# Moving the attention row normalisation from VectorE to ScalarE and GpSimd, with a deeper output ring and shared scratch memory

A Trainium2 kernel in raw Bass, reviewed for correctness before it was run.

## The reference

~~~python
import numpy as np
import jax
import jax.numpy as jnp
def _softmax(x, axis=-1):
    return jax.nn.softmax(x, axis=axis)
def _gelu(x):
    return jax.nn.gelu(x, approximate=True)
def _silu(x):
    return jax.nn.silu(x)
def _sigmoid(x):
    return jax.nn.sigmoid(x)
def _layernorm(x, axis=-1, eps=1e-05):
    m = jnp.mean(x, axis=axis, keepdims=True)
    v = jnp.var(x, axis=axis, keepdims=True)
    return (x - m) / jnp.sqrt(v + eps)
def _scatter_add(tgt, idx, src, axis=0):
    return tgt.at[idx].add(src)
def _segment_sum(src, seg, n):
    return jax.ops.segment_sum(src, seg, n)
kernel_name = 'mk_prb_d1_jaxref_r4_e87aea'
def setup_inputs(seed: int=0):
    np.random.seed(seed)
    _w = jnp.asarray
    def _L0_attn_setup():
        import jax, jax.numpy as jnp
        import numpy as np
        B, S, D = (2, 512, 256)
        H = 16
        DK = 256
        DV = 256
        EPS = 1e-05
        key = jax.random.key(seed)
        k1, k2, k3, k4 = jax.random.split(key, 4)
        x = jax.random.normal(k1, (B, S, D), dtype=jnp.float32)
        Wq = jax.random.normal(k2, (DK, D), dtype=jnp.float32) * 0.02
        Wk = jax.random.normal(k3, (DK, D), dtype=jnp.float32) * 0.02
        Wv = jax.random.normal(k4, (DV, D), dtype=jnp.float32) * 0.02
        return {'x': x, 'Wq': Wq, 'Wk': Wk, 'Wv': Wv}
    _L0_attn_in = _L0_attn_setup()
    def _L0_ffn_setup():
        import jax, jax.numpy as jnp
        import numpy as np
        D_MODEL = 256
        HIDDEN = 1024
        NUM_EXPERTS = 8
        TOP_K = 2
        key = jax.random.key(seed)
        k_x, k_g, k_in, k_out = jax.random.split(key, 4)
        bound_in = 1.0 / HIDDEN
        bound_out = 1.0 / D_MODEL
        x = jax.random.normal(k_x, (2, 512, D_MODEL), dtype=jnp.float32)
        w_gate = jax.random.uniform(k_g, (NUM_EXPERTS, D_MODEL), dtype=jnp.float32, minval=-D_MODEL ** (-0.5), maxval=D_MODEL ** (-0.5))
        w_in = jax.random.uniform(k_in, (NUM_EXPERTS, HIDDEN, D_MODEL), dtype=jnp.float32, minval=-bound_in, maxval=bound_in)
        w_out = jax.random.uniform(k_out, (NUM_EXPERTS, D_MODEL, HIDDEN), dtype=jnp.float32, minval=-bound_out, maxval=bound_out)
        return {'x': x, 'w_gate': w_gate, 'w_in': w_in, 'w_out': w_out}
    _L0_ffn_in = _L0_ffn_setup()
    _d = {'L0_attn_x': _L0_attn_in['x'], 'L0_attn_Wq': _L0_attn_in['Wq'], 'L0_attn_Wk': _L0_attn_in['Wk'], 'L0_attn_Wv': _L0_attn_in['Wv'], 'L0_ffn_w_gate': _L0_ffn_in['w_gate'], 'L0_ffn_w_in': _L0_ffn_in['w_in'], 'L0_ffn_w_out': _L0_ffn_in['w_out']}
    _x0 = _d['L0_attn_x']
    _d['L0_attn_x'] = jax.random.normal(jax.random.fold_in(jax.random.key(seed), 1), (4, 1024, 256), dtype=_x0.dtype)
    del _x0
    return _d
def reference(L0_attn_x, L0_attn_Wq, L0_attn_Wk, L0_attn_Wv, L0_ffn_w_gate, L0_ffn_w_in, L0_ffn_w_out):
    def _L0_attn_ref(x, Wq, Wk, Wv):
        import jax, jax.numpy as jnp
        import numpy as np
        B, S, D = (2, 512, 256)
        H = 16
        DK = 256
        DV = 256
        EPS = 1e-05
        b, s, d = x.shape
        dkh = DK // H
        dvh = DV // H
        Q = (x @ Wq.T).reshape(H, b, s, dkh)
        K = (x @ Wk.T).reshape(H, b, s, dkh)
        V = (x @ Wv.T).reshape(H, b, s, dvh)
        scores = jnp.einsum('hbqd,hbkd->hbqk', Q, K)
        atten = jax.nn.softmax(scores, axis=-1)
        out = jnp.einsum('hbqk,hbkd->hbqd', atten, V).reshape(b, s, -1)
        y = out + x
        mu = jnp.mean(y, axis=(1, 2), keepdims=True)
        var = jnp.var(y, axis=(1, 2), keepdims=True)
        return (y - mu) / jnp.sqrt(var + EPS)
    def _L0_ffn_ref(x, w_gate, w_in, w_out):
        import jax, jax.numpy as jnp
        import numpy as np
        D_MODEL = 256
        HIDDEN = 1024
        NUM_EXPERTS = 8
        TOP_K = 2
        B, S, D = x.shape
        E = w_in.shape[0]
        xt = x.reshape(-1, D)
        logits = (xt @ w_gate.T).astype(jnp.float32)
        top_logits, top_idx = jax.lax.top_k(logits, TOP_K)
        top_gates = jax.nn.softmax(top_logits, axis=-1).astype(x.dtype)
        gates = (jax.nn.one_hot(top_idx, E, dtype=x.dtype) * top_gates[..., None]).sum(axis=1)
        y = jnp.zeros_like(xt)
        for e in range(E):
            h = xt @ w_in[e].T
            y = y + gates[:, e:e + 1] * (h @ w_out[e].T)
        return y.reshape(B, S, D)
    x = L0_attn_x
    xn = _layernorm(x, axis=-1)
    x = x + _L0_attn_ref(xn, L0_attn_Wq, L0_attn_Wk, L0_attn_Wv) + _L0_ffn_ref(xn, L0_ffn_w_gate, L0_ffn_w_in, L0_ffn_w_out)
    return x
_drawn_inputs = setup_inputs
def setup_inputs(seed=0):
    import zlib
    import numpy as np
    out = dict(_drawn_inputs(seed))
    spreads = {}
    factors = {'L0_attn_Wq': 8.0,
     'L0_attn_Wk': 8.0,
     'L0_attn_Wv': 8.0,
     'L0_ffn_w_gate': 22.411,
     'L0_ffn_w_in': 8.0,
     'L0_ffn_w_out': 8.0}
    for name, (base, spread) in spreads.items():
        noise = np.random.default_rng([zlib.crc32(name.encode()), seed]).standard_normal(out[name].shape)
        drawn = base * np.exp(spread * noise) if base else spread * noise
        out[name] = jnp.asarray(drawn.astype(out[name].dtype))
    for name, factor in factors.items():
        out[name] = (out[name] * factor).astype(out[name].dtype)
    return out
~~~

## The kernel before

This version passed the check below.

Parts that the change does not touch are left out, as marked.

~~~python
import concourse.bass as bass
from concourse import mybir
from contextlib import ExitStack
FP32 = mybir.dt.float32
FP32R = mybir.dt.float32r
BF16 = mybir.dt.bfloat16
ALU = mybir.AluOpType
ACT = mybir.ActivationFunctionType
AX = mybir.AxisListType
P = 128
EPS = 1e-5
BIG = 3e38
def attention_and_experts(nc, x, wq_t, wk_t, wv_t, wg_t, w_in, w_out_t, out):
    BATCH, S, D = x.shape
    T = BATCH * S
    NT = T // P
    KT = D // P
    HEADS = 16
    DH = D // HEADS
    NB = HEADS * BATCH
    TB = T // NB
    G = D // DH
    POS = TB * G
    NKT = POS // P
    HALF = POS // 2
    TC = 4
    CH = TC * P
    NC = T // CH
    BC = CH // TB
    E, HID, _ = w_in.shape
    HU = HID // 2 // P
    VW = DH + 1
    TERMS = 3
    FR = DH * TERMS
    SR = FR + 2
    ROWS = P // 2
    SLOTS = 4
    TPB = NT // BATCH
    EARLY = BATCH - 1
    LAG = 2
    AHEAD = 8
    PAIR = 2
    SETS = 3
    BY_VECTOR = E // 4
    x_v = x.rearrange("a (t p) d -> p (a t) d", p=P)
    out_v = out.rearrange("a (t p) d -> p (a t) d", p=P)
    qk_d = nc.dram_tensor("qk_d", [G, 2, 2, DH, T], FP32, kind="Internal").ap()
    feat_d = nc.dram_tensor("feat_d", [NB, 2, 2, DH, POS], FP32, kind="Internal").ap()
    v_d = nc.dram_tensor("v_d", [T, 2, NKT * VW], FP32, kind="Internal").ap()
    ctx = ExitStack()
    with ctx:
        def sb(name, shape, dt=FP32):
            return ctx.enter_context(nc.sbuf_tensor(name, shape, dt))
        def sem(name, n=None):
            if n is None:
                return ctx.enter_context(nc.semaphore(name))
            return [ctx.enter_context(nc.semaphore(f"{name}{i}")) for i in range(n)]
# ... lines 58 to 60 left out
        mtl = sb("mtl", [P, KT, E, D], FP32R)
        wqkh = sb("wqkh", [P, 2, KT, D], FP32R)
        wqkl = sb("wqkl", [P, 2, KT, D], FP32R)
        wvgh = sb("wvgh", [P, KT, D + E], FP32R)
        wvgl = sb("wvgl", [P, KT, D + E], FP32R)
        ident = sb("ident", [P, P])
        onesm = sb("onesm", [P, P])
        xth = sb("xth", [P, SETS, KT, CH], FP32R)
        xtl = sb("xtl", [P, SETS, KT, CH], FP32R)
        stage = sb("stage", [P, 2, 2 * KT, CH])
        wqk = stage[:, 1, 0:2].rearrange("p k t -> p (k t)").rearrange("p (f k d) -> p f k d", f=2, k=KT)
        wvg = stage[:, 1, 2:4].rearrange("p k t -> p (k t)")[:, 0:KT * (D + E)].rearrange("p (k o) -> p k o", k=KT)
        vstage = sb("vstage", [P, TC, 2, NKT, VW])
# ... lines 74 to 76 left out
        var = sb("var", [P, TC])
        veps = sb("veps", [P, TC])
        rstd = sb("rstd", [P, TC])
        mhalf = sb("mhalf", [P, 8])
        epst = sb("epst", [P, 8])
        zero = sb("zero", [P, 8])
        lg = sb("lg", [P, NT, E])
        rank = sb("rank", [P, E])
        picks = sb("picks", [P, 4, NT, E])
        eq, oh1, oh2, lm = (picks[:, i] for i in range(4))
        gates = sb("gates", [P, NT, E])
        top1 = sb("top1", [P, NT])
        top2 = sb("top2", [P, NT])
        first = sb("first", [P, NT])
        gap = sb("gap", [P, NT])
        ex = sb("ex", [P, NT])
        gs = sb("gs", [P, NT])
        g1 = sb("g1", [P, NT])
        g2 = sb("g2", [P, NT])
        wp = sb("wp", [P, 4, POS])
        scaled_by = wp[:, 0:2, :].rearrange("p s (e d) -> p s e d", d=D)
        vsum = wp[:, 2, 0:2 * D].rearrange("p (s d) -> p s d", s=2)
        late_scaled = stage[:, 0].rearrange("p k t -> p (k t)").rearrange("p (s e d) -> p s e d", s=2, d=D)
        late_vsum = stage[:, 1, 0].rearrange("p (s d) -> p s d", s=2)
        outs = [stage[:, i // 2, 2 * (i % 2):2 * (i % 2) + 2].rearrange("p k (t d) -> p (k t) d", d=D) for i in range(4)]
# ... lines 102 to 107 left out
        WS = len(win)
        vb = sb("vb", [P, 2, NKT, VW])
        weights = [picks[:].rearrange("p i t e -> p (i t e)"), vstage[:].rearrange("p t o k v -> p (t o k v)")[:, 0:POS]]
        weights += [wp[:, i, :] for i in (3, 0, 1, 2)]
        negm = sb("negm", [P, 2, NKT])
        mpart = sb("mpart", [P, 2, 2, NKT], FP32R)
        ot = sb("ot", [P, 6, 2, TB])
        rden = sb("rden", [P, 4, 4])
        att = sb("att", [P, D])
        ystat = sb("ystat", [P, NT, 6])
        bmv = sb("bmv", [P, BATCH, 2])
        dev2 = sb("dev2", [P, BATCH])
        bmean = sb("bmean", [P, BATCH, 2])
        bvar = sb("bvar", [P, BATCH])
        brstd = sb("brstd", [P, BATCH])
        bshift = sb("bshift", [P, BATCH])
        ps = ctx.enter_context(nc.psum_tensor("ps", [P, 8, 512], FP32))
        XT_BANK = (0, 1)
        PROJECT_BANK = (2, 3)
        M_BANK = ((4, 5), (6, 7))
        MAX_BANK = (0, 2)
        ST_BANK = (4, 5, 7)
        Y_BANK = (4, 5, 7, 6)
        PV_BANK = 6
        MEAN_BANK = (1, 3)
# ... lines 133 to 175 left out
        turn_ready = sem("turn_ready")
        turn_done = sem("turn_done")
        msplit = sem("msplit")
        mt_ready = sem("mt_ready")
        mrow_in = sem("mrow_in", SLOTS)
        rden_done = sem("rden_done")
        y_done = sem("y_done")
        ystat_done = sem("ystat_done")
        fin_d = sem("fin_d")
        fin_pe = sem("fin_pe")
        fin_pool = sem("fin_pool")
        zd_done = sem("zd_done")
        z_done = sem("z_done")
        o_done = sem("o_done")
        o_out = sem("o_out", 4)
# ... lines 191 to 201 left out
                    max_turn[n + 2, qt] = next_turn()
                if n == 0 and qt == 2:
                    first_turn[1] = next_turn()
                if qt == 2 * LAG - 1 and n % 2 == 1 and n > 1:
                    row_turn[(n - 3) // 2] = next_turn()
        row_turn[NB // 2 - 1] = next_turn()
        def sums_of(t):
            late = t >= NT - 2 * TC
            return (late_scaled if late else scaled_by)[:, t % 2], (late_vsum if late else vsum)[:, t % 2]
        def y_bank_of(t, j):
            return Y_BANK[j] if t < NT - 1 else PV_BANK
        def feature_loads(n):
            for half in range(2):
# ... lines 215 to 220 left out
                yield kf, slice(first + 2 * DH, first + FR), slice(0, HALF), feat_d[n, 1, 0, :, keys]
        def value_loads(n, par):
            for o in range(2):
                yield (vb[o * TB:(o + 1) * TB, par].rearrange("p k v -> p (k v)"),
# ... lines 225 to 229 left out
        def _(sp):
            def load_x(c):
                sp.dma_start(acc[:, TC * c:TC * (c + 1), :], x_v[:, TC * c:TC * (c + 1), :]).then_inc(x_in[c], 16)
            def load_weights(e, s):
                i = 2 * e + s
                slot, earlier = i % WS, i - WS
                if earlier >= 0:
                    sp.wait_ge(*((m_ready, KT * (earlier // 2 + 1)) if earlier % 2 else (half_done, earlier // 2 + 1)))
                rows = slice(e * HID + s * HU * P, e * HID + (s + 1) * HU * P)
                for half, w in ((win, w_in), (wout, w_out_t)):
                    sp.dma_start(half[slot], w.rearrange("e h d -> (e h) d")[rows, :]
                                 .rearrange("(p h) d -> p h d", h=HU)).then_inc(w_in_s[slot], 16)
            def qk_out(c):
                for o in range(2 * KT):
                    for half, done in enumerate((qk_hi, qk_lo)):
                        sp.wait_ge(done, 4 * c + o + 1)
                        sp.dma_start(qk_d[o % 2 * G // 2:(o % 2 + 1) * G // 2, o // 2, half, :, c * CH:(c + 1) * CH],
                                     stage[:, half, o, :]).then_inc(qk_stored, 16)
            def regroup(n):
                c = n // BC
                if n % BC == 0:
                    sp.wait_ge(qk_stored, 128 * (c + 1))
                sp.dma_start(feat_d[n].rearrange("f h d (g t) -> (f h d) g t", t=TB),
                             qk_d[:, :, :, :, n * TB:(n + 1) * TB].rearrange("g f h d t -> (f h d) g t")
# ... lines 254 to 256 left out
            for dst, w in ((wvg[:, :, 0:D], wv_t), (wvg[:, :, D:D + E], wg_t), (wqk[:, 0], wq_t), (wqk[:, 1], wk_t)):
                sp.dma_start(dst, w.rearrange("(k p) o -> p k o", p=P)).then_inc(w_small, 16)
            load_weights(0, 1)
            for e in range(1, E):
# ... lines 261 to 264 left out
                if e == E // 2:
                    qk_out(0)
            sp.wait_ge(m_ready, KT * (E - 2))
            for c in range(NC // 2, NC):
                load_x(c)
            qk_out(1)
            def features(n):
                slot = n % SLOTS
                for dst, rows, columns, source in feature_loads(n):
                    sp.dma_start(dst[rows, slot, columns].bitcast(FP32), source).then_inc(feat_in[slot], 16)
            def values(n):
                par = n % 2
                for dst, source in value_loads(n, par):
                    sp.dma_start(dst, source).then_inc(vb_in[par], 16)
            def max_rows(n):
                slot, par = n % SLOTS, n % 2
                if n < 2:
                    sp.wait_ge(turn_done, first_turn[n] + 1)
                else:
                    sp.wait_ge(pv_evac, n - 1)
                for half in range(2):
                    first = half * ROWS + FR
                    sp.dma_start(qf[first:first + 2, slot, :].bitcast(FP32), ot[0:2 * NKT, 4:6, par, :]
                                 ).then_inc(mrow_in[slot], 16)
            for n in range(AHEAD):
                regroup(n)
            sp.wait_ge(att_const, 2)
            sp.wait_ge(m_ready, KT * E)
            for n in range(SLOTS):
                sp.wait_ge(regrouped[n % AHEAD], 16 * (n // AHEAD + 1))
                features(n)
            for c in range(PAIR, NC):
                qk_out(c)
            sp.wait_ge(v_stored, 16 * NC)
            values(0)
            max_rows(0)
            for n in range(NB - 1):
                max_rows(n + 1)
                if n:
                    sp.wait_ge(pv_done, NKT * n)
                values(n + 1)
                if n + AHEAD < NB:
                    regroup(n + AHEAD)
                if n + SLOTS < NB:
                    for half in range(2):
                        sp.wait_ge(st_ready[half], NKT * (n + 1))
                    sp.wait_ge(regrouped[(n + SLOTS) % AHEAD], 16 * ((n + SLOTS) // AHEAD + 1))
                    features(n + SLOTS)
            pieces = [(c, c % 4, 0, TC) for c in range(EARLY * NC // BATCH)]
            pieces += [(c, c % 4, h * TC // 2, TC // 2) for c in range(EARLY * NC // BATCH, NC) for h in range(2)]
            for i, (c, p, t, n) in enumerate(pieces):
                sp.wait_ge(o_done, i + 1)
                sp.dma_start(out_v[:, TC * c + t:TC * c + t + n, :], outs[p][:, t:t + n]).then_inc(o_out[p], 16)
            for p in range(4):
                sp.wait_ge(o_out[p], 16 * sum(slot == p for _, slot, _, _ in pieces))
        @block.gpsimd
        def _(pool):
            nc.gpsimd.memset(ident[:], 0.0).then_inc(const_step, 1)
            nc.gpsimd.memset(onesm[:], 1.0 / P).then_inc(const_step, 1)
            for value, tile in ((-0.5, mhalf), (EPS, epst), (0.0, zero)):
                nc.gpsimd.memset(tile[:], value).then_inc(const_step, 1)
            for e in range(E):
                nc.gpsimd.memset(rank[:, e:e + 1], float(E - e)).then_inc(const_step, 1)
            pool.wait_ge(const_step, 5 + E)
            nc.gpsimd.affine_select(out=ident[:], in_=ident[:], compare_op=ALU.not_equal, fill=1.0,
                                    base=0, pattern=[[-1, P]], channel_multiplier=1).then_inc(const_step, 1)
            nc.gpsimd.memset(kf[:].bitcast(FP32), 1.0).then_inc(att_const, 1)
            def scale_of_chunk(c):
                pool.wait_ge(mv_done, 2 * (c + 1))
                nc.gpsimd.tensor_tensor(veps[:], var[:], epst[:, 0:TC], ALU.add).then_inc(veps_done, 1)
                pool.wait_ge(veps_done, c + 1)
                nc.gpsimd.tensor_tensor(rstd[:], veps[:], mhalf[:, 0:TC], ALU.pow).then_inc(rstd_done, 1)
            for c in range(NC // 2):
                scale_of_chunk(c)
            def add_scaled(t):
                tile = acc[:, bass.ds(t, 1), :].rearrange("p o d -> p (o d)")
                scaled, total = sums_of(t)
                for j in range(E // 2 - BY_VECTOR):
                    pool.wait_ge(ff_scaled[j], 2 * (t + 1))
                nc.gpsimd.tensor_tensor(scaled[:, 0:2], scaled[:, 0:2], scaled[:, 2:4], ALU.add).then_inc(ff_step, 1)
                pool.wait_ge(ff_step, 3 * t + 1)
                nc.gpsimd.tensor_tensor(scaled[:, 0], scaled[:, 0], scaled[:, 1], ALU.add).then_inc(ff_step, 1)
                for j in range(BY_VECTOR):
                    pool.wait_ge(ff_added[j], 2 * (t + 1))
                pool.wait_ge(ff_step, 3 * t + 2)
                nc.gpsimd.tensor_tensor(total, total, scaled[:, 0], ALU.add).then_inc(ff_step, 1)
                pool.wait_ge(ff_step, 3 * t + 3)
                nc.gpsimd.tensor_tensor(tile, tile, total, ALU.add).then_inc(ff_sum, 1)
            def residual(pair):
                pool.wait_ge(turn_done, row_turn[pair] + 1)
                nc.gpsimd.tensor_tensor(xn[:, bass.ds(pair, 1), :].rearrange("p o d -> p (o d)"),
                                        xn[:, bass.ds(pair, 1), :].rearrange("p o d -> p (o d)"),
                                        att[:], ALU.add).then_inc(y_done, 1)
            def max_halves(n):
                par = n % 2
                pool.wait_ge(turn_done, max_turn[n, NKT - 1] + 1)
                if n in (2, 3):
                    pool.wait_ge(turn_ready, first_turn[n - 2] + 1)
                elif n > 3:
                    pool.wait_ge(mt_ready, n - 3)
                nc.gpsimd.tensor_tensor(mpart[:, par, 0], negm[:, par], zero[:], ALU.add).then_inc(msplit, 1)
                pool.wait_ge(msplit, 2 * n + 1)
                nc.gpsimd.tensor_tensor(mpart[:, par, 1], negm[:, par], mpart[:, par, 0].bitcast(FP32), ALU.subtract
                                        ).then_inc(msplit, 1)
            for t in range(NT):
                if t % TC == 0 and t // TC + NC // 2 < NC:
                    scale_of_chunk(t // TC + NC // 2)
                add_scaled(t)
                if t == NT - TC - 1:
                    max_halves(0)
                elif t == NT - 2:
                    max_halves(1)
            for n in range(2, NB):
                if n % 2 == 1 and n >= 5:
                    residual((n - 5) // 2)
                max_halves(n)
            def batch_rstd(part, entries):
                pool.wait_ge(fin_d, 7 * part + 6)
                nc.gpsimd.tensor_tensor(brstd[:, entries], bvar[:, entries],
                                        mhalf[:, 0:entries.stop - entries.start], ALU.pow).then_inc(fin_pool, 1)
            batch_rstd(0, slice(0, EARLY))
            residual(NB // 2 - 2)
# ... lines 387 to 389 left out
        def _(act):
            act.wait_ge(w_small, 64)
            nc.scalar.copy(wvgh[:], wvg).then_inc(w_hi, 1)
            nc.scalar.copy(wqkh[:], wqk).then_inc(w_hi, 1)
            def m_out(e):
                for dh in range(KT):
                    act.wait_ge(m_ready, KT * e + dh + 1)
                    nc.scalar.copy(mth[:, dh, bass.ds(e, 1), :].rearrange("p o d -> p (o d)"),
                                   ps[:, M_BANK[e % 2][dh], 0:D]).then_inc(mh_done, 1)
            def xt_out(c):
                if c >= SETS:
                    act.wait_ge(y_ready[-1], TC * (c - SETS + 1))
                for kt in range(KT):
                    act.wait_ge(xt_psum, KT * c + kt + 1)
                    nc.scalar.copy(xth[:, c % SETS, kt, :], ps[:, XT_BANK[kt], :]).then_inc(xth_done, 1)
            def v_out(c, t):
                if t == 0:
                    act.wait_ge(ones_done, 1)
                    act.wait_ge(v_stored, 16 * c)
                act.wait_ge(project_ready, 2 * TC * c + t + 1)
                bank = PROJECT_BANK[t % 2]
                nc.scalar.copy(lg[:, TC * c + t, :], ps[:, bank, D:D + E]).then_inc(v_evac, 1)
                nc.scalar.copy(vstage[:, t, :, :, 0:DH], ps[:, bank, 0:D]
                               .rearrange("p (k o d) -> p o k d", o=2, d=DH)).then_inc(v_evac, 1)
# ... lines 414 to 476 left out
            def exps(n, j, h, b):
                unit = NKT * n + 2 * j + h
                if unit == 2 and b == 0:
                    act.wait_ge(ff_sum, NT - 1)
                act.wait_ge(st_ready[b], unit + 1)
                used = NKT * n + 2 * j + b - len(weights)
                if h == 0 and used >= 0:
                    act.wait_ge(pv_done, used + 1)
                nc.scalar.activation(weight_tile(n, j, b)[:, h * HALF:(h + 1) * HALF], ps[:, ST_BANK[(2 * unit + b) % 3], :],
                                     ACT.Exp).then_inc(exp_done, 1)
            def pv_out(n):
                act.wait_ge(pv_done, NKT * (n + 1))
                groups = 4
                if n + 2 < NB:
                    act.wait_ge(mt_ready, n + 1)
                    act.wait_ge(mrow_in[n % SLOTS], 32 * (n // SLOTS + 1))
                    groups = 6
                if n >= 2:
                    act.wait_ge(turn_ready, row_turn[n // 2 - 1] + 1)
                nc.scalar.copy(ot[:, 0:groups, n % 2, :], ps[:, PV_BANK, 0:groups * TB].rearrange("p (g t) -> p g t", t=TB)
                               ).then_inc(pv_evac, 1)
            for n in range(NB):
                for j in range(NKT // 2):
                    for h, b in ((0, 0), (0, 1), (1, 0), (1, 1)):
                        exps(n, j, h, b)
                        if n == 0 and b == 1 and BY_VECTOR <= 2 * j + h < E // 2:
                            scale_experts(NT - 1, 2 * j + h)
                        if (j, h, b) == (LAG - 1, 1, 0) and n:
                            pv_out(n - 1)
            pv_out(NB - 1)
            act.wait_ge(fin_d, 14)
            for p in range(2):
                act.wait_ge(o_done, EARLY * NC // BATCH)
                first_tile = EARLY * TPB + TC * p
                for h in range(2):
                    t = slice(h * TC // 2, (h + 1) * TC // 2)
                    nc.scalar.activation(xn[:, first_tile + t.start:first_tile + t.stop, :], xn[:, first_tile + t.start:first_tile + t.stop, :], ACT.Identity,
                                         bias=bshift[:, EARLY:BATCH], scale=brstd[:, EARLY:BATCH]).then_inc(z_done, 1)
        @block.vector
        def _(dve):
            nc.vector.memset(vstage[:, :, :, :, DH:VW], 1.0).then_inc(ones_done, 1)
            nc.vector.memset(ot[:], 0.0).then_inc(att_const, 1)
            def token_statistics(c):
                dve.wait_ge(x_in[c], 16)
# ... lines 521 to 523 left out
                dve.wait_ge(stats_done, TC * (c + 1))
                nc.vector.tensor_tensor(part[:, 0], st[:, :, 1], st[:, :, 4], ALU.add).then_inc(part_done, 1)
                nc.vector.tensor_tensor(part[:, 1], st[:, :, 1], st[:, :, 4], ALU.subtract).then_inc(part_done, 1)
                nc.vector.tensor_tensor(part[:, 2], st[:, :, 2], st[:, :, 5], ALU.add).then_inc(part_done, 1)
                dve.wait_ge(part_done, 4 * c + 3)
                nc.vector.tensor_scalar(mean[:], part[:, 0], 0.5, None, ALU.mult).then_inc(mv_done, 1)
                nc.vector.scalar_tensor_tensor(out=part[:, 3], in0=part[:, 1], scalar=0.25, in1=part[:, 1],
                                               op0=ALU.mult, op1=ALU.mult).then_inc(part_done, 1)
                dve.wait_ge(part_done, 4 * c + 4)
                nc.vector.scalar_tensor_tensor(out=var[:], in0=part[:, 2], scalar=1.0 / D, in1=part[:, 3],
                                               op0=ALU.mult, op1=ALU.add).then_inc(mv_done, 1)
            def normalise_tokens(c):
                dve.wait_ge(rstd_done, c + 1)
# ... lines 537 to 597 left out
            def add_experts(t, j):
                tile = acc[:, bass.ds(t, 1), :].rearrange("p o d -> p (o d)")
                if j == 0 and t >= 2:
                    dve.wait_ge(ff_sum, t - 1)
                if j == 0 and t == NT - 2 * TC:
                    dve.wait_ge(qk_stored, 128 * NC)
                dve.wait_ge(y_ready[j], t + 1)
                for h, total in enumerate((tile, sums_of(t)[1])):
# ... lines 606 to 609 left out
                    if j == 0 and h == 1:
                        nc.vector.tensor_scalar(total, product, gate, None, ALU.mult).then_inc(ff_added[j], 1)
                    else:
                        nc.vector.scalar_tensor_tensor(out=total, in0=product, scalar=gate, in1=total,
                                                       op0=ALU.mult, op1=ALU.add).then_inc(ff_added[j], 1)
            def maxima(n, qt):
                turn = max_turn[n, qt]
                if qt == 0 and n >= 2:
                    dve.wait_ge(msplit, 2 * (n - 1))
                dve.wait_ge(turn_ready, turn + 1)
                b = MAX_BANK[turn % 2]
                nc.vector.tensor_reduce(negm[:, n % 2, qt:qt + 1], ps[:, b:b + 2, :].rearrange("p b c -> p (b c)"),
                                        AX.X, ALU.max, negate=True).then_inc(turn_done, 1)
            def first_rows(n):
                turn = first_turn[n]
                dve.wait_ge(turn_ready, turn + 1)
                nc.vector.tensor_copy(ot[0:2 * NKT, 4:6, n, :], ps[0:2 * NKT, MAX_BANK[turn % 2], 0:P].rearrange("p (g t) -> p g t", t=TB)
                                      ).then_inc(turn_done, 1)
            def normalise(pair):
                turn = row_turn[pair]
                o = ps[:, MAX_BANK[turn % 2], :].rearrange("p (g c v) -> p g c v", g=4, c=4)
                dve.wait_ge(turn_ready, turn + 1)
                nc.vector.reciprocal(rden[:], o[:, :, :, DH]).then_inc(rden_done, 1)
                dve.wait_ge(rden_done, pair + 1)
                if pair:
                    dve.wait_ge(y_done, pair)
                nc.vector.tensor_tensor(att[:].rearrange("p (c g d) -> p g c d", c=4, g=4), o[:, :, :, 0:DH],
                                        rden[:].unsqueeze(3).to_broadcast([P, 4, 4, DH]), ALU.mult
                                        ).then_inc(turn_done, 1)
            def statistics(pair):
                dve.wait_ge(y_done, pair + 1)
                nc.vector.bn_stats(ystat[:, pair, :], xn[:, pair, :]).then_inc(ystat_done, 1)
            token_statistics(0)
            normalise_tokens(0)
# ... lines 644 to 662 left out
            for o in range(2, 4):
                qk_lo_half(1, o)
            dve.wait_ge(const_step, 6 + E)
            first_choice(0)
            second_choice(0)
# ... lines 668 to 700 left out
            for n in range(NB - 2):
                for qt in range(NKT):
# ... lines 703 to 705 left out
                    if n == 0 and qt == E // 2 - 1:
                        dve.wait_ge(ff_scaled[-1], 2 * NT)
                        nc.vector.memset(ps[:, PV_BANK, 0:POS // 4 + P], 0.0).then_inc(att_const, 1)
                    if n == 0 and qt == 2:
                        first_rows(1)
                    if n % 2 == 1 and n > 1:
                        if qt == 2 * LAG - 1:
                            normalise((n - 3) // 2)
                        elif qt == NKT - 1:
                            statistics((n - 3) // 2)
            def aggregate(part, entries):
                dve.wait_ge(ystat_done, TPB * entries.stop)
                for b in range(entries.start, entries.stop):
                    last_aggr = nc.vector.bn_aggr(bmv[:, b, :], ystat[:, b * TPB:(b + 1) * TPB, :].rearrange("p t s -> p (t s)"))
                last_aggr.then_inc(fin_d, 1)
            def deviations(part, entries):
                n = entries.stop - entries.start
                dve.wait_ge(fin_pe, 2 * part + 1)
# ... lines 724 to 728 left out
                dve.wait_ge(fin_d, 7 * part + 3)
                nc.vector.tensor_tensor(dev2[:, entries], dev2[:, entries], dev2[:, entries], ALU.mult).then_inc(fin_d, 1)
            def variances(part, entries):
                dve.wait_ge(fin_pe, 2 * part + 2)
                nc.vector.tensor_tensor(bvar[:, entries], bmean[:, entries, 1],
                                        ps[:, MEAN_BANK[1], 0:entries.stop - entries.start], ALU.add).then_inc(fin_d, 1)
                dve.wait_ge(fin_d, 7 * part + 5)
                nc.vector.tensor_scalar(bvar[:, entries], bvar[:, entries], EPS, None, ALU.add).then_inc(fin_d, 1)
                dve.wait_ge(fin_pool, part + 1)
                nc.vector.scalar_tensor_tensor(out=bshift[:, entries], in0=bmean[:, entries, 0], scalar=-1.0,
                                               in1=brstd[:, entries], op0=ALU.mult, op1=ALU.mult).then_inc(fin_d, 1)
            early, late = slice(0, EARLY), slice(EARLY, BATCH)
            aggregate(0, early)
            deviations(0, early)
            variances(0, early)
            dve.wait_ge(ff_sum, NT)
            dve.wait_ge(fin_d, 7)
            for c in range(EARLY * NC // BATCH):
                if c == BATCH - 1:
                    normalise(NB // 2 - 2)
                elif c == BATCH:
                    statistics(NB // 2 - 2)
                b = c * BATCH // NC
                nc.vector.tensor_scalar(xn[:, TC * c:TC * (c + 1), :], xn[:, TC * c:TC * (c + 1), :], brstd[:, b:b + 1], bshift[:, b:b + 1],
                                        ALU.mult, ALU.add).then_inc(zd_done, 1)
                dve.wait_ge(zd_done, c + 1)
                if c >= 4:
                    dve.wait_ge(o_out[c % 4], 16)
                nc.vector.tensor_tensor(outs[c % 4], xn[:, TC * c:TC * (c + 1), :], acc[:, TC * c:TC * (c + 1), :], ALU.add).then_inc(o_done, 1)
            normalise(NB // 2 - 1)
            statistics(NB // 2 - 1)
# ... lines 760 to 762 left out
            for p in range(2):
                c = EARLY * NC // BATCH + p
                dve.wait_ge(o_out[c % 4], 16 * (c // 4))
                for h in range(2):
# ... lines 767 to 769 left out
                    nc.vector.tensor_tensor(outs[c % 4][:, t], xn[:, first_tile + t.start:first_tile + t.stop, :], acc[:, first_tile + t.start:first_tile + t.stop, :],
                                            ALU.add).then_inc(o_done, 1)
        @block.tensor
        def _(pe):
# ... lines 774 to 846 left out
            def y_bank(t, j):
# ... lines 848 to 853 left out
                elif t == NT - 1:
                    pe.wait_ge(ff_scaled[-1 if j == 0 else j - 1 - BY_VECTOR], 2 * (NT - 1) if j == 0 else 2 * NT)
                tokens = slice(t % TC * P, (t % TC + 1) * P)
                products = [(v, m, kt) for kt in range(KT) for v, m in ((xth, mth), (xth, mtl), (xtl, mth))]
# ... lines 858 to 872 left out
                            project_qk(c, 2 * (i - 2) + j // 2)
                    y_bank(t, j)
            def half_rows(half, last):
                return slice(half * ROWS, half * ROWS + last)
            def free_turn(turn):
                if turn >= 2:
                    pe.wait_ge(turn_done, turn - 1)
            def max_scores(n, qt, halves=(0, 1)):
                u, turn = n % SLOTS, max_turn[n, qt]
                if qt == 0:
                    pe.wait_ge(feat_in[u], 128 * (n // SLOTS + 1))
                free_turn(turn)
                for half in halves:
# ... lines 886 to 888 left out
                if halves != (1,):
                    last.then_inc(turn_ready, 1)
            def scores(n, j, h, half):
                u, unit = n % SLOTS, NKT * n + 2 * j + h
                if j == 0 and h == 0:
                    pe.wait_ge(mrow_in[u], 32 * (n // SLOTS + 1))
                if unit:
                    pe.wait_ge(exp_done, 2 * unit - 2 + half)
                if 2 * unit + half < len(ST_BANK):
                    y_of_bank = Y_BANK.index(ST_BANK[2 * unit + half])
                    pe.wait_ge(*((ff_added[y_of_bank], 2 * (NT - 1)) if y_of_bank < BY_VECTOR else (ff_scaled[y_of_bank - BY_VECTOR], 2 * (NT - 1))))
                rows = half_rows(half, SR)
                nc.tensor.matmul(ps[:, ST_BANK[(2 * unit + half) % 3], :], kf[rows, u, j * P:(j + 1) * P],
                                 qf[rows, u, h * HALF:(h + 1) * HALF], start=True, stop=True
                                 ).then_inc(st_ready[half], 1)
            def crossed_scores(n, j, h):
# ... lines 905 to 908 left out
                scores(n, j, h, 1)
            def sum_values(n, j, b):
                if j == 0 and b == 0:
                    pe.wait_ge(vb_in[n % 2], 32 * (n // 2 + 1))
# ... lines 913 to 923 left out
            def to_token_rows(pair):
                turn = row_turn[pair]
                pe.wait_ge(pv_evac, 2 * pair + 2)
                free_turn(turn)
                for g in range(4):
                    last = nc.tensor.transpose(ps[:, MAX_BANK[turn % 2], g * P:(g + 1) * P],
                                               ot[:, g].rearrange("p b t -> p (b t)"), ident[:])
                last.then_inc(turn_ready, 1)
            def maxima_to_rows(n):
                pe.wait_ge(msplit, 2 * (n + 1))
                source = mpart[:, n % 2].bitcast(FP32).rearrange("p w q -> p (w q)")
                if n < 2:
                    turn = first_turn[n]
                    free_turn(turn)
                    nc.tensor.transpose(ps[0:2 * NKT, MAX_BANK[turn % 2], 0:P], source, ident[:]).then_inc(turn_ready, 1)
                else:
                    nc.tensor.transpose(ps[0:2 * NKT, PV_BANK, 4 * TB:4 * TB + P], source, ident[:]).then_inc(mt_ready, 1)
            def mean_over_partitions(part, entries, which):
                n = entries.stop - entries.start
                if which == 0:
                    pe.wait_ge(fin_d, 7 * part + 1)
                    nc.tensor.matmul(ps[:, MEAN_BANK[0], 0:2 * n], onesm[:], bmv[:, entries, :].rearrange("p b s -> p (b s)"),
                                     start=True, stop=True).then_inc(fin_pe, 1)
                else:
                    pe.wait_ge(fin_d, 7 * part + 4)
                    nc.tensor.matmul(ps[:, MEAN_BANK[1], 0:n], onesm[:], dev2[:, entries], start=True, stop=True
                                     ).then_inc(fin_pe, 1)
            pe.wait_ge(qk_lo, 4 * NC)
            pe.wait_ge(att_const, 2)
            for t in range(NT - 2 * TC, NT - 1):
                for j in range(E // 2):
                    y_bank(t, j)
# ... lines 956 to 961 left out
            for n in range(NB):
                for j in range(NKT // 2):
                    for h in range(2):
                        crossed_scores(n, j, h)
                        if n == 0 and j < E // 4:
                            y_bank(NT - 1, 2 * j + h)
                        if n == 0 and j == 1 and h == 0:
                            maxima_to_rows(1)
                        if n == NB - 2 and j in (1, 3) and h == 0:
                            mean_over_partitions(0, slice(0, EARLY), j // 2)
                        if j >= LAG:
                            sum_values(n, j - LAG, h)
                        elif n:
                            sum_values(n - 1, NKT // 2 + j - LAG, h)
                        if n and j == LAG - 1 and h == 1:
                            if n + 1 < NB:
                                maxima_to_rows(n + 1)
                            if n % 2 == 1 and n > 1:
                                to_token_rows((n - 3) // 2)
            for j in range(NKT // 2 - LAG, NKT // 2):
# ... lines 982 to 986 left out
def build(nc, arrays, out_shape):
    args = [nc.dram_tensor(name, a.shape, mybir.dt.from_np(a.dtype), kind="ExternalInput").ap()
            for name, a in arrays.items()]
    result = nc.dram_tensor("result", out_shape, FP32, kind="ExternalOutput").ap()
# ... lines 991 to 1012 left out
~~~

## The change

VectorE sets the pace of the attention loop because it serves every maxima turn and also normalises each pair of heads. For all pairs but the last, ScalarE now copies the transposed rows out of PSUM, and GpSimd takes the reciprocal, scales, and adds into the residual. The `ot` ring grows from two to four heads so that ScalarE need not wait for the current transposes, and both value sums of a step are issued together. Routing scratch, `lg`, `att`, `ystat` and `onesm` share memory whose lifetimes do not meet, which pays for the larger ring.

~~~diff
--- before.py
+++ after.py
@@ -39,8 +39,9 @@
     EARLY = BATCH - 1
     LAG = 2
     AHEAD = 8
     PAIR = 2
+    HELD = 4
     SETS = 3
     BY_VECTOR = E // 4
     x_v = x.rearrange("a (t p) d -> p (a t) d", p=P)
     out_v = out.rearrange("a (t p) d -> p (a t) d", p=P)
@@ -63,9 +64,8 @@
         wqkl = sb("wqkl", [P, 2, KT, D], FP32R)
         wvgh = sb("wvgh", [P, KT, D + E], FP32R)
         wvgl = sb("wvgl", [P, KT, D + E], FP32R)
         ident = sb("ident", [P, P])
-        onesm = sb("onesm", [P, P])
         xth = sb("xth", [P, SETS, KT, CH], FP32R)
         xtl = sb("xtl", [P, SETS, KT, CH], FP32R)
         stage = sb("stage", [P, 2, 2 * KT, CH])
         wqk = stage[:, 1, 0:2].rearrange("p k t -> p (k t)").rearrange("p (f k d) -> p f k d", f=2, k=KT)
@@ -79,21 +79,16 @@
         rstd = sb("rstd", [P, TC])
         mhalf = sb("mhalf", [P, 8])
         epst = sb("epst", [P, 8])
         zero = sb("zero", [P, 8])
-        lg = sb("lg", [P, NT, E])
+        choice = sb("choice", [P, 2 * NT * E])
+        lg = choice[:, 0:NT * E].rearrange("p (t e) -> p t e", e=E)
         rank = sb("rank", [P, E])
         picks = sb("picks", [P, 4, NT, E])
         eq, oh1, oh2, lm = (picks[:, i] for i in range(4))
         gates = sb("gates", [P, NT, E])
-        top1 = sb("top1", [P, NT])
-        top2 = sb("top2", [P, NT])
-        first = sb("first", [P, NT])
-        gap = sb("gap", [P, NT])
-        ex = sb("ex", [P, NT])
-        gs = sb("gs", [P, NT])
-        g1 = sb("g1", [P, NT])
-        g2 = sb("g2", [P, NT])
+        onesm = gates[:].rearrange("p t e -> p (t e)")[:, 0:P]
+        top1, top2, first, gap, ex, gs, g1, g2 = (choice[:, NT * (E + i):NT * (E + i + 1)] for i in range(8))
         wp = sb("wp", [P, 4, POS])
         scaled_by = wp[:, 0:2, :].rearrange("p s (e d) -> p s e d", d=D)
         vsum = wp[:, 2, 0:2 * D].rearrange("p (s d) -> p s d", s=2)
         late_scaled = stage[:, 0].rearrange("p k t -> p (k t)").rearrange("p (s e d) -> p s e d", s=2, d=D)
@@ -110,12 +105,14 @@
         weights = [picks[:].rearrange("p i t e -> p (i t e)"), vstage[:].rearrange("p t o k v -> p (t o k v)")[:, 0:POS]]
         weights += [wp[:, i, :] for i in (3, 0, 1, 2)]
         negm = sb("negm", [P, 2, NKT])
         mpart = sb("mpart", [P, 2, 2, NKT], FP32R)
-        ot = sb("ot", [P, 6, 2, TB])
+        ot = sb("ot", [P, 6, HELD, TB])
         rden = sb("rden", [P, 4, 4])
-        att = sb("att", [P, D])
-        ystat = sb("ystat", [P, NT, 6])
+        rows = choice[:, 0:16 * VW].rearrange("p (g c v) -> p g c v", g=4, c=4)
+        minus = sb("minus", [P, 4, 4])
+        att = choice[:, 0:D]
+        ystat = choice[:, 16 * VW:16 * VW + 6 * NT].rearrange("p (t s) -> p t s", s=6)
         bmv = sb("bmv", [P, BATCH, 2])
         dev2 = sb("dev2", [P, BATCH])
         bmean = sb("bmean", [P, BATCH, 2])
         bvar = sb("bvar", [P, BATCH])
@@ -178,10 +175,13 @@
         msplit = sem("msplit")
         mt_ready = sem("mt_ready")
         mrow_in = sem("mrow_in", SLOTS)
         rden_done = sem("rden_done")
+        rows_copied = sem("rows_copied")
+        rows_step = sem("rows_step")
         y_done = sem("y_done")
         ystat_done = sem("ystat_done")
+        means_const = sem("means_const")
         fin_d = sem("fin_d")
         fin_pe = sem("fin_pe")
         fin_pool = sem("fin_pool")
         zd_done = sem("zd_done")
@@ -204,8 +204,11 @@
                     first_turn[1] = next_turn()
                 if qt == 2 * LAG - 1 and n % 2 == 1 and n > 1:
                     row_turn[(n - 3) // 2] = next_turn()
         row_turn[NB // 2 - 1] = next_turn()
+        copied_turns = [row_turn[pair] for pair in range(NB // 2 - 1)]
+        def served(turn):
+            return turn + 1 - sum(row <= turn for row in copied_turns)
         def sums_of(t):
             late = t >= NT - 2 * TC
             return (late_scaled if late else scaled_by)[:, t % 2], (late_vsum if late else vsum)[:, t % 2]
         def y_bank_of(t, j):
@@ -276,16 +279,16 @@
                 par = n % 2
                 for dst, source in value_loads(n, par):
                     sp.dma_start(dst, source).then_inc(vb_in[par], 16)
             def max_rows(n):
-                slot, par = n % SLOTS, n % 2
+                slot = n % SLOTS
                 if n < 2:
-                    sp.wait_ge(turn_done, first_turn[n] + 1)
+                    sp.wait_ge(turn_done, served(first_turn[n]))
                 else:
                     sp.wait_ge(pv_evac, n - 1)
                 for half in range(2):
                     first = half * ROWS + FR
-                    sp.dma_start(qf[first:first + 2, slot, :].bitcast(FP32), ot[0:2 * NKT, 4:6, par, :]
+                    sp.dma_start(qf[first:first + 2, slot, :].bitcast(FP32), ot[0:2 * NKT, 4:6, n if n < 2 else (n - 2) % HELD, :]
                                  ).then_inc(mrow_in[slot], 16)
             for n in range(AHEAD):
                 regroup(n)
             sp.wait_ge(att_const, 2)
@@ -319,10 +322,9 @@
                 sp.wait_ge(o_out[p], 16 * sum(slot == p for _, slot, _, _ in pieces))
         @block.gpsimd
         def _(pool):
             nc.gpsimd.memset(ident[:], 0.0).then_inc(const_step, 1)
-            nc.gpsimd.memset(onesm[:], 1.0 / P).then_inc(const_step, 1)
-            for value, tile in ((-0.5, mhalf), (EPS, epst), (0.0, zero)):
+            for value, tile in ((-0.5, mhalf), (EPS, epst), (0.0, zero), (-1.0, minus)):
                 nc.gpsimd.memset(tile[:], value).then_inc(const_step, 1)
             for e in range(E):
                 nc.gpsimd.memset(rank[:, e:e + 1], float(E - e)).then_inc(const_step, 1)
             pool.wait_ge(const_step, 5 + E)
@@ -350,15 +352,24 @@
                 nc.gpsimd.tensor_tensor(total, total, scaled[:, 0], ALU.add).then_inc(ff_step, 1)
                 pool.wait_ge(ff_step, 3 * t + 3)
                 nc.gpsimd.tensor_tensor(tile, tile, total, ALU.add).then_inc(ff_sum, 1)
             def residual(pair):
-                pool.wait_ge(turn_done, row_turn[pair] + 1)
-                nc.gpsimd.tensor_tensor(xn[:, bass.ds(pair, 1), :].rearrange("p o d -> p (o d)"),
-                                        xn[:, bass.ds(pair, 1), :].rearrange("p o d -> p (o d)"),
-                                        att[:], ALU.add).then_inc(y_done, 1)
+                tile = xn[:, bass.ds(pair, 1), :].rearrange("p o d -> p (o d)")
+                if pair == NB // 2 - 1:
+                    pool.wait_ge(turn_done, served(row_turn[pair]))
+                    nc.gpsimd.tensor_tensor(tile, tile, att, ALU.add).then_inc(y_done, 1)
+                    return
+                pool.wait_ge(rows_copied, pair + 1)
+                nc.gpsimd.tensor_tensor(rden[:], rows[:, :, :, DH], minus[:], ALU.pow).then_inc(rows_step, 1)
+                pool.wait_ge(rows_step, 2 * pair + 1)
+                nc.gpsimd.tensor_tensor(rows[:, :, :, 0:DH], rows[:, :, :, 0:DH],
+                                        rden[:].unsqueeze(3).to_broadcast([P, 4, 4, DH]), ALU.mult).then_inc(rows_step, 1)
+                pool.wait_ge(rows_step, 2 * pair + 2)
+                tile = xn[:, bass.ds(pair, 1), :].rearrange("p o (c g d) -> p (o g) c d", c=4, g=4)
+                nc.gpsimd.tensor_tensor(tile, tile, rows[:, :, :, 0:DH], ALU.add).then_inc(y_done, 1)
             def max_halves(n):
                 par = n % 2
-                pool.wait_ge(turn_done, max_turn[n, NKT - 1] + 1)
+                pool.wait_ge(turn_done, served(max_turn[n, NKT - 1]))
                 if n in (2, 3):
                     pool.wait_ge(turn_ready, first_turn[n - 2] + 1)
                 elif n > 3:
                     pool.wait_ge(mt_ready, n - 3)
@@ -373,8 +384,10 @@
                 if t == NT - TC - 1:
                     max_halves(0)
                 elif t == NT - 2:
                     max_halves(1)
+            pool.wait_ge(ff_sum, NT)
+            nc.gpsimd.memset(onesm, 1.0 / P).then_inc(means_const, 1)
             for n in range(2, NB):
                 if n % 2 == 1 and n >= 5:
                     residual((n - 5) // 2)
                 max_halves(n)
@@ -490,20 +503,29 @@
                 if n + 2 < NB:
                     act.wait_ge(mt_ready, n + 1)
                     act.wait_ge(mrow_in[n % SLOTS], 32 * (n // SLOTS + 1))
                     groups = 6
-                if n >= 2:
-                    act.wait_ge(turn_ready, row_turn[n // 2 - 1] + 1)
-                nc.scalar.copy(ot[:, 0:groups, n % 2, :], ps[:, PV_BANK, 0:groups * TB].rearrange("p (g t) -> p g t", t=TB)
+                if n >= HELD:
+                    act.wait_ge(turn_ready, row_turn[(n - HELD) // 2] + 1)
+                nc.scalar.copy(ot[:, 0:groups, n % HELD, :], ps[:, PV_BANK, 0:groups * TB].rearrange("p (g t) -> p g t", t=TB)
                                ).then_inc(pv_evac, 1)
+            def copy_rows(pair):
+                turn = row_turn[pair]
+                act.wait_ge(turn_ready, turn + 1)
+                if pair:
+                    act.wait_ge(y_done, pair)
+                nc.scalar.copy(rows, ps[:, MAX_BANK[turn % 2], :].rearrange("p (g c v) -> p g c v", g=4, c=4)[:, :, :, 0:VW]
+                               ).then_inc(rows_copied, 1)
             for n in range(NB):
                 for j in range(NKT // 2):
                     for h, b in ((0, 0), (0, 1), (1, 0), (1, 1)):
                         exps(n, j, h, b)
                         if n == 0 and b == 1 and BY_VECTOR <= 2 * j + h < E // 2:
                             scale_experts(NT - 1, 2 * j + h)
                         if (j, h, b) == (LAG - 1, 1, 0) and n:
                             pv_out(n - 1)
+                    if j == LAG - 1 and n % 2 == 1 and n > 1:
+                        copy_rows((n - 3) // 2)
             pv_out(NB - 1)
             act.wait_ge(fin_d, 14)
             for p in range(2):
                 act.wait_ge(o_done, EARLY * NC // BATCH)
@@ -628,13 +650,12 @@
             def normalise(pair):
                 turn = row_turn[pair]
                 o = ps[:, MAX_BANK[turn % 2], :].rearrange("p (g c v) -> p g c v", g=4, c=4)
                 dve.wait_ge(turn_ready, turn + 1)
+                dve.wait_ge(y_done, pair)
                 nc.vector.reciprocal(rden[:], o[:, :, :, DH]).then_inc(rden_done, 1)
-                dve.wait_ge(rden_done, pair + 1)
-                if pair:
-                    dve.wait_ge(y_done, pair)
-                nc.vector.tensor_tensor(att[:].rearrange("p (c g d) -> p g c d", c=4, g=4), o[:, :, :, 0:DH],
+                dve.wait_ge(rden_done, 1)
+                nc.vector.tensor_tensor(att.rearrange("p (c g d) -> p g c d", c=4, g=4), o[:, :, :, 0:DH],
                                         rden[:].unsqueeze(3).to_broadcast([P, 4, 4, DH]), ALU.mult
                                         ).then_inc(turn_done, 1)
             def statistics(pair):
                 dve.wait_ge(y_done, pair + 1)
@@ -708,11 +729,9 @@
                         nc.vector.memset(ps[:, PV_BANK, 0:POS // 4 + P], 0.0).then_inc(att_const, 1)
                     if n == 0 and qt == 2:
                         first_rows(1)
                     if n % 2 == 1 and n > 1:
-                        if qt == 2 * LAG - 1:
-                            normalise((n - 3) // 2)
-                        elif qt == NKT - 1:
+                        if qt == NKT - 1:
                             statistics((n - 3) // 2)
             def aggregate(part, entries):
                 dve.wait_ge(ystat_done, TPB * entries.stop)
                 for b in range(entries.start, entries.stop):
@@ -743,11 +762,9 @@
             variances(0, early)
             dve.wait_ge(ff_sum, NT)
             dve.wait_ge(fin_d, 7)
             for c in range(EARLY * NC // BATCH):
-                if c == BATCH - 1:
-                    normalise(NB // 2 - 2)
-                elif c == BATCH:
+                if c == BATCH:
                     statistics(NB // 2 - 2)
                 b = c * BATCH // NC
                 nc.vector.tensor_scalar(xn[:, TC * c:TC * (c + 1), :], xn[:, TC * c:TC * (c + 1), :], brstd[:, b:b + 1], bshift[:, b:b + 1],
                                         ALU.mult, ALU.add).then_inc(zd_done, 1)
@@ -875,9 +892,12 @@
             def half_rows(half, last):
                 return slice(half * ROWS, half * ROWS + last)
             def free_turn(turn):
                 if turn >= 2:
-                    pe.wait_ge(turn_done, turn - 1)
+                    if turn - 2 in copied_turns:
+                        pe.wait_ge(rows_copied, copied_turns.index(turn - 2) + 1)
+                    else:
+                        pe.wait_ge(turn_done, served(turn - 2))
             def max_scores(n, qt, halves=(0, 1)):
                 u, turn = n % SLOTS, max_turn[n, qt]
                 if qt == 0:
                     pe.wait_ge(feat_in[u], 128 * (n // SLOTS + 1))
@@ -926,9 +946,9 @@
                 pe.wait_ge(pv_evac, 2 * pair + 2)
                 free_turn(turn)
                 for g in range(4):
                     last = nc.tensor.transpose(ps[:, MAX_BANK[turn % 2], g * P:(g + 1) * P],
-                                               ot[:, g].rearrange("p b t -> p (b t)"), ident[:])
+                                               ot[:, g, 2 * pair % HELD:2 * pair % HELD + 2].rearrange("p b t -> p (b t)"), ident[:])
                 last.then_inc(turn_ready, 1)
             def maxima_to_rows(n):
                 pe.wait_ge(msplit, 2 * (n + 1))
                 source = mpart[:, n % 2].bitcast(FP32).rearrange("p w q -> p (w q)")
@@ -940,14 +960,15 @@
                     nc.tensor.transpose(ps[0:2 * NKT, PV_BANK, 4 * TB:4 * TB + P], source, ident[:]).then_inc(mt_ready, 1)
             def mean_over_partitions(part, entries, which):
                 n = entries.stop - entries.start
                 if which == 0:
+                    pe.wait_ge(means_const, 1)
                     pe.wait_ge(fin_d, 7 * part + 1)
-                    nc.tensor.matmul(ps[:, MEAN_BANK[0], 0:2 * n], onesm[:], bmv[:, entries, :].rearrange("p b s -> p (b s)"),
+                    nc.tensor.matmul(ps[:, MEAN_BANK[0], 0:2 * n], onesm, bmv[:, entries, :].rearrange("p b s -> p (b s)"),
                                      start=True, stop=True).then_inc(fin_pe, 1)
                 else:
                     pe.wait_ge(fin_d, 7 * part + 4)
-                    nc.tensor.matmul(ps[:, MEAN_BANK[1], 0:n], onesm[:], dev2[:, entries], start=True, stop=True
+                    nc.tensor.matmul(ps[:, MEAN_BANK[1], 0:n], onesm, dev2[:, entries], start=True, stop=True
                                      ).then_inc(fin_pe, 1)
             pe.wait_ge(qk_lo, 4 * NC)
             pe.wait_ge(att_const, 2)
             for t in range(NT - 2 * TC, NT - 1):
@@ -968,12 +989,13 @@
                         if n == 0 and j == 1 and h == 0:
                             maxima_to_rows(1)
                         if n == NB - 2 and j in (1, 3) and h == 0:
                             mean_over_partitions(0, slice(0, EARLY), j // 2)
-                        if j >= LAG:
-                            sum_values(n, j - LAG, h)
-                        elif n:
-                            sum_values(n - 1, NKT // 2 + j - LAG, h)
+                        for b in range(2 * h):
+                            if j >= LAG:
+                                sum_values(n, j - LAG, b)
+                            elif n:
+                                sum_values(n - 1, NKT // 2 + j - LAG, b)
                         if n and j == LAG - 1 and h == 1:
                             if n + 1 < NB:
                                 maxima_to_rows(n + 1)
                             if n % 2 == 1 and n > 1:
~~~

## The check

The check is the build for the chip, then a run in the instruction-level simulator with its race detector on. The run must end, and the outputs must be finite and agree with the reference within bounds. The ways it can end:

A. it passes
B. a data race: two accesses to the same memory (SBUF, PSUM or DRAM) that nothing orders, a PSUM bank conflict among them
C. a semaphore race: a wait that different increments can meet, or an increment or clear that is not ordered with a wait and can change what the wait sees
D. deadlock or hang: instructions wait on each other for ever, whether the build finds the cycle, the simulator stops, or the run times out
E. NaN or inf turns up in an output or on the way
F. wrong values: finite, but they differ from the reference by more than the check allows
G. a read of memory that was never written or still holds another tile's data, or an access out of bounds
H. the build refuses the kernel: no space, an operand or instruction that the hardware rules do not allow, or a check of the builder such as low-precision accumulation
I. the chip stops the program with an error

## The review, before the run

Sizes: NT=32, NB=64, NKT=8, HELD=4, six weight tiles, 32 row pairs of which 31 are copied.

**Turn counting.** `turn_done` is now raised only by VectorE for maxima, first rows and the last pair. `served(turn)` subtracts the copied rows at or before that turn. The total is 512 + 2 + 32 = 546 turns. For the last row turn, `served` gives 546 − 31 = 515, which equals 512 + 2 + 1 VectorE increments. `free_turn` waits on `rows_copied` when turn−2 was copied, so banks 0 and 2 are not rewritten under ScalarE's read. The mean matmuls use banks 1 and 3 and sit behind `fin_d`, after every maxima read.

**`ot` ring.** `pv_out(n)` writes slot n%4, last held by head n−4 of pair (n−4)//2. It waits for `row_turn[(n - HELD) // 2] + 1`. The transpose reads slots `2 * pair % HELD` and the next one, which match heads 2·pair and 2·pair+1. Groups 4:6 of that slot were read by the DMA of `max_rows(n-2)`, while the wait names head n. The order still holds: `pv_done` ≥ 8(n+1) follows `scores(n-2)`, which waited on that DMA's `mrow_in`. For n<2 the slot is n, and `mrow_in` of the same head guards it.

**`rows`, `rden`, `att`.** `copy_rows(pair)` waits `y_done` ≥ pair, so the previous residual has finished reading. GpSimd waits `rows_copied`, then `rows_step` 2·pair+1 and 2·pair+2, with two increments per pair. The last `normalise` waits `y_done` ≥ 31 before it writes `rden` and `att`. `rden_done` reaches 1 in the single remaining call.

**Shared scratch.** `choice` has 512 columns: `rows` takes 0:272 and `ystat` 272:464, which are disjoint. `lg` and the routing vectors are dead before trip 3, since the last tile's gates are consumed in trip 0. `onesm` overwrites `gates` after `ff_sum` ≥ 32. GpSimd only reaches that count after all `ff_scaled` and `ff_added` counts, so both readers of the gates are done. PE waits `means_const`.

**Deadlock.** PE's trip n, (j,h)=(2,1) waits for `rows_copied`. ScalarE reaches that copy needing only PE work up to (1,1) and the residual of the pair before, whose rows were copied in trip n−2. VectorE's `statistics` in trip n needs that copy and GpSimd's next odd step, both independent of VectorE's trip n+1. With the sums moved to h=1, `exps(n,j,0,b)` needs `sum_values(n,j-3,b)`, issued at PE (j−1,1). The scores ahead of it need no exponential later than (j−1,0,0). The order inside bank 6, including `maxima_to_rows`, is unchanged.

**Constants.** `const_step` still reaches 1 + 4 + 8 = 13 = 5+E before `affine_select`. `minus` replaces `onesm` in the count.

**Layout and numerics.** PSUM columns are (g c v) with v=32, and 17 are copied. The tile view puts g outside c, as the old `att` view did. Denominators are sums of exponentials, so `pow` with −1 is finite, and GpSimd already uses `pow`. It touches only SBUF here; the Trainium skill's PSUM page bars it from PSUM.

**Space.** The change frees 512+1024+1024+1024+768 bytes per partition and adds 2048+64+3072, a net 832. Visible tensors plus likely sizes for the hidden ones come to about 212,000 bytes before. The Trainium skill's SBUF page leaves roughly 208 KiB (212,992), so it fits, but narrowly.

**Least trusted place.** It is `"p o (c g d) -> p (o g) c d"` in `residual`. It merges a size-one axis of step 256 with g of step 16 and count 4. That is sound mathematically, but a strict contiguity check would refuse it. The tight space is the second build risk. The name `rows` is reused only as a local in the visible nested functions.

Chances: A 81%, B 4%, C 1%, D 3%, E 1%, F 2%, G 1%, H 7%, I 0%.

Forecast: A.

## The result

The version passed the check. It also gave the right result on a Trainium2 chip.

## An earlier try

An earlier version of this change produced NaN or inf:

~~~text
NonfiniteError: dt.float32@ps_set+3584:[[4096, 128], [1, 512]]_acted has 67 nonfinite elements, 0.10223388671875%
~~~

From that version to this one:

~~~diff
--- before.py
+++ after.py
@@ -281,19 +281,19 @@
                     sp.dma_start(dst, source).then_inc(vb_in[par], 16)
             def max_rows(n):
                 slot = n % SLOTS
                 if n < 2:
                     sp.wait_ge(turn_done, served(first_turn[n]))
                 else:
                     sp.wait_ge(pv_evac, n - 1)
                 for half in range(2):
                     first = half * ROWS + FR
-                    sp.dma_start(qf[first:first + 2, slot, :].bitcast(FP32), ot[0:2 * NKT, 4:6, n % HELD, :]
+                    sp.dma_start(qf[first:first + 2, slot, :].bitcast(FP32), ot[0:2 * NKT, 4:6, n if n < 2 else (n - 2) % HELD, :]
                                  ).then_inc(mrow_in[slot], 16)
             for n in range(AHEAD):
                 regroup(n)
             sp.wait_ge(att_const, 2)
             sp.wait_ge(m_ready, KT * E)
             for n in range(SLOTS):
                 sp.wait_ge(regrouped[n % AHEAD], 16 * (n // AHEAD + 1))
                 features(n)
             for c in range(PAIR, NC):
~~~

## Which parts matter

Each of these was run through the same check:

- the change without its part at lines 280 to 360 (from `slot, par = n % SLOTS, n % 2`) of the kernel before: failed with a data race ("RaceCondition: Single-core race (core 0) / READ(choice) without proper synchronization with prior op WRITE(choice) which is Activation instruction #330, but this READ is only synchronized with Activation instructions through #326. / Prior Instruction I-2861 : ACT TensorCopy wait:S[turn_ready]>=47 out=[dt.float32@choice_set:[[512, 128], [1, 272]]] in=[dt.float32@ps_set:[[4096, 128], [32, 16], [1, 17]]]  update:S[rows_copied]++1")
- the change without its part at lines 377 to 506 (from `for n in range(2, NB):`) of the kernel before: deadlocked ("DeadlockException: Deadlock detected! / simulate(): machine quiescent with 19 timeline(s) still parked — deadlock: /   core 0 I-1840: parked on SemWait { wait: SyncWait { sync_type: semaphore, id: 181, ant_name: Some("rows_copied"), wait_mode: sem_ge_imm, wait_value: Some(1), wait_reg: None }, receive_overhead_ns: 35 }")
- the change without its part at lines 632 to 879 (from `nc.vector.reciprocal(rden[:], o[:, :, :, DH]).then_inc(rden_done, 1)`) of the kernel before: failed with a data race ("PsumBankConflict: PSUM bank conflict (core 0): Activation READ(ps) and the earlier DVE READ(ps) both use PSUM bank 0, partitions 0-31, and nothing orders them: the earlier instruction is DVE instruction #428 and engine Activation is only synchronized with DVE instructions through #426. Two engines may not access one 2048-byte PSUM bank within the same 32-partition quadrant at the same time, reads included and whether or not their bytes overlap (here partitions 0-127 on DVE and 0-127 on Activation): the bank is one single-ported RAM per partition and the ")

## Why

The riskiest place is the row of maxima that travels through `ot`. `maxima_to_rows(n)` for n ≥ 2 transposes head n's maxima into `PV_BANK`, columns `4 * TB` onward. `pv_out(n-2)` then copies them into groups 4:6 of slot `(n - 2) % HELD`. `max_rows(n)` waits for exactly that copy with `sp.wait_ge(pv_evac, n - 1)`, and now reads `n if n < 2 else (n - 2) % HELD`.

The earlier try decides this point, since it differed only in reading `n % HELD`. With two slots, n and n−2 have the same residue, so the old `par` was right. With four they do not.

By count, heads 2 and 3 then read slots 2 and 3, which only `nc.vector.memset(ot[:], 0.0)` had written. `pv_out(2)` cannot come first, because it waits for head 2's sums, which need its scores, which wait on `mrow_in`. Head 4 would read head 2's maxima in slot 0.

No maximum, or the wrong one, is then subtracted before `ACT.Exp`. The message names `ps_set+3584`, which is 7·512, so bank 7, one of `ST_BANK`. It counts 67 nonfinite elements, 0.102 % of 128·512. That fits an exponential that overflowed. No ordering fault was reported in that try: `pv_out(n)` waits for `mrow_in` of head n, whose DMA read the same slot. The order was right and the contents were wrong.

The second place is who serves a row turn. After the change ScalarE alone reads the 31 copied turns. With the VectorE and `free_turn` part left out, VectorE normalises again as well. The result was a PSUM bank conflict, two reads of bank 0 that nothing orders. In the full change, `free_turn` makes PE wait `rows_copied` before reusing such a bank, and VectorE's next read there waits `turn_ready`.

The third place is `rows`, inside `choice`. GpSimd must wait `rows_copied`, not `turn_done`. With the `max_rows` and GpSimd part left out, the old `residual` waited on `turn_done`. The run stopped on a READ(choice) unordered against an ACT copy that waits `turn_ready` ≥ 47. Sixteen turns for heads 0 and 1, one for `first_turn[0]`, nine in trip 0, eight each in trips 1 and 2 and four in trip 3 make 46. So 47 is `row_turn[0] + 1`, if the left-out lines give the first seventeen. The message does not name the reader; GpSimd's old `residual` is the one that fits. In the other direction, `act.wait_ge(y_done, pair)` keeps ScalarE from overwriting rows still in use.

With the ScalarE part left out, and GpSimd's new `onesm` memset with it, two waiters stand in code order: GpSimd in `residual(0)`, at n = 5 of its loop, and PE in `free_turn` after the first row turn. There is no holder. `copy_rows` is the only source of `rows_copied`, and it is gone. The printed timeline is parked on `rows_copied` ≥ 1, and its engine is not named.

`served` keeps `turn_done` exact: 546 turns less 31 copied give 515, which is 512 maxima, two first rows and one last `normalise`. A wait left at `turn + 1` would ask for a count too high by the copied rows before it (no run isolates this).

Each part left out covers many lines. The runs therefore do not test `served`, the shared `gates`/`onesm` memory, the moved value sums or the new `row_turn` wait in `pv_out` one by one. For these only the pass and the counting speak.

## On a chip

The result states that this version also gave the right values on a Trainium2 chip, so correctness there does not rest on the simulator alone. The Trainium skill's page on PSUM says that the hardware does not arbitrate a bank collision but raises an error and may return wrong data, so the order that the simulator checks between ScalarE and VectorE matters on silicon too. Whether the change saves time on the chip is shown by nothing here.

## The review in hindsight

The forecast was right. The step that decided it was to map each slot of the `ot` ring to a head: "Groups 4:6 of that slot were read by the DMA of `max_rows(n-2)`, while the wait names head n." It saw that writer and reader are two heads apart and found the order in `scores(n-2)`.

There is one real flaw. For groups 4:6 that paragraph proves only that nothing is overwritten too early. It never says that the slot holds the right head's maxima, namely that `pv_out(n-2)` writes `(n - 2) % HELD` and `max_rows(n)` reads it. The earlier try failed on exactly that, with no ordering fault reported.

The least trust went to the `rearrange` in `residual`, which built, while the slot index was not listed as a risk. The space figure of "about 212,000 bytes" rested on guessed sizes of left-out tensors. The build settles that it fits, not that the figure is right.

The turn arithmetic, the single reader of each copied turn and the `rows_copied` waits were named correctly. Two of the runs with a part left out failed where the single reader or a `rows_copied` wait was removed; the third deadlocked because nothing raised `rows_copied`.

## What to carry to other kernels

When a ring grows from two slots, recheck every index taken modulo its size: n and n−2 share a slot modulo 2 but not modulo 4. Check the contents as well as the order, because the earlier try read the wrong slot and its reported failure was nonfinite values, not a race. When a step moves to another engine, recheck all its waits, among them those of the next consumer, of the bank's next writer, and of every count the old engine used to raise.
